# A change to a kernel

A Trainium2 kernel in raw Bass. Each change is traced through the code before it is run; then its result is given, and at the end why.

## The inputs

From the reference program:

~~~python
kernel_name = 'mk_xattn_ffn_d1_seqx_r4_8fc46e'
~~~

The reference program's inputs, by name, type and shape:

~~~text
x: float32 [16, 256, 256]
ctx_1024: float32 [16, 256, 256]
L0_xattn_Wq: float32 [256, 256]
L0_xattn_bq: float32 [256]
L0_xattn_Wk: float32 [256, 256]
L0_xattn_bk: float32 [256]
L0_xattn_Wv: float32 [256, 256]
L0_xattn_bv: float32 [256]
L0_xattn_Wo: float32 [256, 256]
L0_xattn_bo: float32 [256]
L0_ffn_router_w: float32 [8, 256]
L0_ffn_router_b: float32 [8]
L0_ffn_expert_w: float32 [8, 256, 256]
L0_ffn_expert_b: float32 [8, 256]
~~~

## The kernel

This version passes the check below. Parts that the changes do not touch are left out, as marked.

~~~python
import concourse.bass as bass
from concourse import mybir
from contextlib import ExitStack
import numpy as np
F32 = mybir.dt.float32
BF16 = mybir.dt.bfloat16
I32 = mybir.dt.int32
ALU = mybir.AluOpType
ACT = mybir.ActivationFunctionType
AX = mybir.AxisListType
P = 128
D = 256
S = 256
H = 16
HD = D // H
DT = D // P
TT = S // P
HT = H // DT
NSLOT = 6
Q_PART = (0, 0, 0, 1, 1, 2)
K_PART = (0, 1, 2, 0, 1, 0)
MROW = NSLOT * HD
STACK = MROW + 3
VW = 32
SCALE = HD ** -0.5
EPS = 1e-5
E = 8
NBANK = 3
RING = 8
ROW = D + 4
# ... lines 31 to 36 stand in the diff
         ("a", -1), ("t1", 2), ("o0", -1), ("m0", 1), ("o1", -1), ("c", -2), ("v", 1))
ORDER = [name for name, _ in SMALL]
BANK = dict(zip(ORDER, (0, 1, 2, 0, 1, 2, 0, 1, 2, 0, 2, 1, 0, 2)))
READ_BY = {"q0": ("q_moved", 2, 1), "q1": ("q_moved", 2, 2), "k": ("k_moved", 1, 1), "v": ("v_moved", 1, 1),
# ... lines 41 to 44 left out
class Batch:
    def __init__(self, i, c, per=2):
        self.i, self.c, self.per = i, c, per
    def __add__(self, n):
        return Batch(self.i, self.c + n, self.per)
    @property
    def fixed(self):
        return isinstance(self.i, int)
    def times(self, a, b=0):
        k = a * self.c + b
        assert k >= 0 and (self.fixed or not b or k > 0)
        return k if self.fixed else self.i * (self.per * a) + k
    @property
    def par(self):
        return self.c % self.per
    def half(self, a, b=0):
        k = a * (self.c // self.per) + b
        assert k >= 0 and (self.fixed or not b or k > 0)
        return k if self.fixed else self.i * a + k
    def after(self, n):
        assert self.fixed or self.c >= n
        return self.c >= n
    def is_(self, n):
# ... lines 68 to 74 stand in the diff
    DR = D + E
    REGION = (NT + 1) * P
    R_DESC, R_TILE, R_SLOT, R_BASE, R_ROW, R_TRI = np.cumsum([0, E, NT, NS, E, NS]).tolist()
    with ExitStack() as ctx:
        def sb(name, shape, dt=F32):
            return ctx.enter_context(nc.sbuf_tensor(name, shape, dt))
        def pb(name):
            return ctx.enter_context(nc.psum_tensor(name, [P, 512], F32))
        def sem(name):
            return ctx.enter_context(nc.semaphore(name))
# ... lines 85 to 91 stand in the diff
        ident_b = sb("ident_b", [P, P], BF16)
        powers = sb("powers", [P, TT])
# ... lines 94 to 99 left out
        rstd1 = sb("rstd1", [P, 2, TT])
        flat = sb("flat", [P, 2, TT, D])
        by_cos = sb("by_cos", [P, TT, D])
        by_sin = sb("by_sin", [P, TT, D])
        roped = [sb(f"roped{p}", [P, 2, TT, D]) for p in range(2)]
        part = [sb(f"part{t}", [P, 2, 3, S], BF16) for t in range(DT)]
        rest = sb("rest", [P, 2, S])
        stack = [sb(f"stack{p}", [P, H, 2, S], BF16) for p in range(2)]
        v_ext = [sb(f"v_ext{p}", [P, TT, H, VW]) for p in range(2)]
# ... lines 109 to 114 left out
        rden = sb("rden", [P, TT, H])
        normed = sb("normed", [P, TT, D])
# ... lines 117 to 124 stand in the diff
        ids = sb("ids", [P, NT])
        logit = sb("logit", [P, NT, E])
        row = [sb(f"row{p}", [P, TT, ROW]) for p in range(2)]
# ... lines 128 to 130 left out
        logits = sb("logits", [P, TT, E])
# ... lines 132 to 139 left out
        base = sb("base", [P, E])
        place = sb("place", [P, TT, E])
        slot_f = sb("slot_f", [P, TT])
        slot_i = [sb(f"slot_i{p}", [P, TT], I32) for p in range(2)]
        count = sb("count", [P, E])
# ... lines 145 to 152 stand in the diff
        start_i = sb("start_i", [P, NS], I32)
        sorted_x = [sb(f"sorted_x{n}", [P, ROW]) for n in range(USETS)]
        sorted_t = [sb(f"sorted_t{n}", [P, DT, P]) for n in range(TBANK)]
        index = [sb(f"index{n}", [P, 1], I32) for n in range(USETS)]
# ... lines 157 to 161 left out
        ps_st = [pb(f"ps_st{n}") for n in range(2)]
        ps_sm = [pb(f"ps_sm{n}") for n in range(2)]
        ps_pv = pb("ps_pv")
# ... lines 165 to 171 stand in the diff
                 "part0_made", "part1_made", "part2_made", "max_split", "rden_done", "w_mean", "w_centred", "stats2", "ve2_done",
                 "rstd2_done", "router_made", "router_ready", "routed", "exps_done", "tri_made", "counted", "e_in",
                 "table_in", "planned", "padded", "e_normed", "e_turned", "e_moved", "e_made", "e_biased", "e_done", "waited"]
# ... lines 175 to 183 left out
        by_expert = nc.dram_tensor("by_expert", [E * REGION + (E - 1) * P, ROW], F32).ap()
        def no_wait(eng):
            eng.sem_inc(s["waited"], 1)
# ... lines 187 to 206 left out
        def wait_bank_read(eng, b, name):
            n, at = ORDER.index(name), b
            while True:
# ... lines 210 to 216 left out
                of = at + SMALL[n][1]
                if of.real(NB):
# ... lines 219 to 226 stand in the diff
            def load_t(b):
                if not b.real(NB):
                    return
                if b.after(2):
                    sp.wait_ge(s["q_made"], b.times(2, -2))
                    sp.wait_ge(s["k_made"], b.times(1, -1))
                sp.dma_start(xt[b.par][:], x_t[bass.ds(b.times(1), 1)].rearrange("b p t s -> p (b t) s")).then_inc(xt_in[b.par], 16)
                sp.dma_start(ct[b.par][:], ctx_t[bass.ds(b.times(1), 1)].rearrange("b p t s -> p (b t) s")).then_inc(ct_in[b.par], 16)
            def load_v(b):
                if not b.real(NB):
                    return
                if b.after(2):
                    sp.wait_ge(s["v_made"], b.times(1, -1))
                sp.dma_start(cv[b.par][:], ctx_t[bass.ds(b.times(1), 1)].rearrange("b p t s -> p (b t) s")).then_inc(cv_in[b.par], 16)
            def fill_stack(b, t):
                if not b.real(NB):
                    return
                sp.wait_ge(s["part2_made"], b.times(2, t + 1))
                no_wait(sp)
                if b.after(2):
                    sp.wait_ge(s["scores_t"], b.times(H, -2 * H + HT * (t + 1)))
                both = part[t][:].rearrange("p a n s -> p (a n) s")
                for slot in range(NSLOT):
                    first, second = Q_PART[slot], 3 + K_PART[slot]
                    sp.dma_start(stack[b.par][HD * slot:HD * (slot + 1), HT * t:HT * (t + 1)],
                                 both[:, first:second + 1:second - first]).then_inc(stack_in[b.par][t], 16)
            def fill_max(b, t):
                if not b.real(NB):
# ... lines 255 to 274 stand in the diff
                if b.is_(-2):
                    sp.dma_start(table[:], route).then_inc(s["table_in"], 16)
                    sp.dma_start(ids[:], token_ids).then_inc(s["table_in"], 16)
                if b.is_(0):
                    for e_sb, e in ((w_e, expert_t), (b_e, expert_b.partition_broadcast(P))):
# ... lines 280 to 298 stand in the diff
                start = sp.value_load(start_i[0:1, bass.ds(j.times(1), 1)], min_val=0, max_val=E * REGION + (E - 2) * P)
                if j.after(USETS):
                    sp.wait_ge(s["e_done"], j.times(1, 1 - USETS))
                    no_wait(sp)
                sp.dma_start(sorted_x[j.par][:], by_expert[bass.ds(start, P)]).then_inc(sorted_in[j.par], 16)
            sorted_steps(sp, load_sorted)
            for n in range(USETS):
                sp.wait_ge(out_done[n], 16 * len(range(n, NS, USETS)))
# ... lines 307 to 330 stand in the diff
                    last = mm(ps_x[BANK[f"q{n}"]][:, 0:DR], xt[b.par][:, t, P * n:P * (n + 1)], w_q[:, t],
                              start=t == 0, stop=t == DT - 1)
                last.then_inc(s["q_made"], 1)
            def project_kv(b, step, name, n, src, w, arrived, made):
# ... lines 335 to 340 stand in the diff
                    last = mm(ps_x[BANK[name]][:, D * n:D * (n + 1)], src[b.par][:, t, P * n:P * (n + 1)], w[:, t],
                              start=t == 0, stop=t == DT - 1)
                if n == TT - 1:
                    last.then_inc(s[made], 1)
# ... lines 345 to 350 stand in the diff
                for qk in range(2):
                    for n in range(TT):
                        last = nc.tensor.transpose(bank[:, S * qk + P * n:S * qk + P * (n + 1)],
                                                   roped[b.par][:, qk, n, P * t:P * (t + 1)], ident[:])
                last.then_inc(s["turned"], 1)
            def turn_max(b, step, t):
                if not b.real(NB):
                    return
                pe.wait_ge(s["max_split"], b.times(8, 4 * (t + 1)))
                wait_bank_read(pe, step, f"m{t}")
                bank = ps_x[BANK[f"m{t}"]][:].bitcast(BF16)
                for n in range(TT):
                    last = nc.tensor.transpose(bank[0:3 * HT, P * n:P * (n + 1)],
                                               mpart[:, t, n].rearrange("p a h -> p (a h)"), ident_b[:])
                last.then_inc(s["max_turned"], 1)
# ... lines 366 to 371 stand in the diff
                    pe.wait_ge(s["exp_done"], b.times(H, h - 1))
                for n in range(TT):
                    last = mm(ps_st[h % 2][:, S * n:S * (n + 1)], stack[b.par][0:STACK, h, 1, P * n:P * (n + 1)],
                              stack[b.par][0:STACK, h, 0, :], start=True, stop=True)
                last.then_inc(s["scores_t"], 1)
            def score(b, h):
# ... lines 378 to 381 left out
                if h >= 2 or b.after(1):
                    pe.wait_ge(s["max_done"], b.times(H, h - 1))
                for n in range(TT):
                    last = mm(ps_sm[h % 2][:, S * n:S * (n + 1)], stack[b.par][0:MROW, h, 0, P * n:P * (n + 1)],
                              stack[b.par][0:MROW, h, 1, :], start=True, stop=True)
                last.then_inc(s["scores"], 1)
            def prob_v(b, g):
                if not b.real(NB):
                    return
                pe.wait_ge(s["exp_done"], b.times(H, 4 * g + 4))
                if g == 0:
                    pe.wait_ge(s["v_moved"], b.times(1, 1))
                if g % 2 == 0 and (g or b.after(1)):
                    pe.wait_ge(s["pv_moved"], b.times(2, g // 2))
                for n in range(TT):
                    for j in range(4):
                        h = 4 * g + j
                        last = mm(ps_pv[32 * j:32 * (j + 1), S * (g % 2):S * (g % 2 + 1)], v_ext[b.par][:, n, h, :],
                                  prob[h % RING][:, n, :], start=n == 0, stop=n == TT - 1)
                last.then_inc(s["pv_done"], 1)
            def turn_heads(b, n):
# ... lines 403 to 406 left out
                for g in range(4):
                    last = nc.tensor.transpose(ps_x[BANK[f"n{n}"]][:, P * g:P * (g + 1)], heads_t[:, g, P * n:P * (n + 1)], ident[:])
                last.then_inc(s["heads_turned"], 1)
            def turn_normed(b):
# ... lines 411 to 414 left out
                for t in range(DT):
                    for n in range(TT):
                        last = nc.tensor.transpose(ps_x[BANK["a"]][:, S * t + P * n:S * t + P * (n + 1)],
                                                   normed[:, n, P * t:P * (t + 1)], ident[:])
                last.then_inc(s["normed_turned"], 1)
            def project_out(b, n):
                if not b.real(NB):
                    return
                if n == 0:
                    pe.wait_ge(s["normed_moved"], b.times(1, 1))
                    if b.is_(0):
                        pe.wait_ge(s["router_ready"], 3)
                wait_bank_read(pe, b + 1, f"o{n}")
                for t in range(DT):
                    last = mm(ps_x[BANK[f"o{n}"]][:, 0:DR], normed_t[:, t, P * n:P * (n + 1)], w_o[:, t],
                              start=t == 0, stop=t == DT - 1)
                last.then_inc(s["projected"], 1)
            def count_chosen(b):
# ... lines 433 to 444 left out
                mm(bank[:, 2 * E:3 * E], ones_b[:], ch[1], start=False, stop=True).then_inc(s["counted"], 1)
            def step(b):
                def k_of(n):
                    project_kv(b + 3, b, "k", n, ct, w_k, ct_in, "k_made")
                def v_of(n):
                    project_kv(b + 1, b, "v", n, cv, w_v, cv_in, "v_made")
                small = {
# ... lines 452 to 458 stand in the diff
                    7: lambda: k_of(0),
                    8: lambda: k_of(1),
# ... lines 461 to 468 left out
                for h in range(H):
                    score_t(b, h)
                    score(b + 1, h)
# ... lines 472 to 478 stand in the diff
                    return
                pe.wait_ge(s["e_normed"], j.times(1, 1))
                if j.after(TBANK):
                    pe.wait_ge(s["e_moved"], j.times(1, 1 - TBANK))
                n = j.par % TBANK
                for t in range(DT):
                    last = nc.tensor.transpose(ps_turn[n][:, P * t:P * (t + 1)], sorted_n[n][:, P * t:P * (t + 1)], ident[:])
                last.then_inc(s["e_turned"], 1)
            def expert(j):
# ... lines 488 to 494 left out
                for t in range(DT):
                    last = mm(ps_made[n][:, 0:D], sorted_t[n][:, t], w_e[:, t, bass.ds(e, 1)].rearrange("p e d -> p (e d)"),
                              start=t == 0, stop=t == DT - 1)
                last.then_inc(s["e_made"], 1)
            sorted_steps(pe, lambda j: (turn_sorted(j), expert(j + -1)))
        @block.scalar
        def _(act):
            def exp(b, h):
                if not b.real(NB):
                    return
                act.wait_ge(s["scores_t"], b.times(H, h + 1))
# ... lines 506 to 576 left out
            def move_turned(j):
# ... lines 578 to 583 left out
                nc.scalar.copy(sorted_t[n][:].rearrange("p t s -> p (t s)"), ps_turn[n][:, 0:D]).then_inc(s["e_moved"], 1)
            normalise(Batch(0, 0, USETS))
            sorted_steps(act, lambda j: (normalise(j + 1), move_turned(j)))
# ... lines 587 to 606 stand in the diff
                dve.wait_ge(s["scores"], b.times(H, h + 1))
                if h % HT == 0 and b.after(1):
# ... lines 609 to 611 left out
            def split_max(b, t, n):
                if not b.real(NB):
                    return
                if n == 0:
                    dve.wait_ge(s["max_done"], b.times(H, HT * (t + 1)))
                    if b.after(1):
                        dve.wait_ge(s["max_turned"], b.times(2, t - 1))
                    op = v.tensor_copy(mpart[:, t, :, 0], nmax[:, t])
                else:
                    dve.wait_ge(s["max_split"], b.times(8, 4 * t + n))
                    if n == 1:
                        op = v.tensor_tensor(nrest[:], nmax[:, t], mpart[:, t, :, 0], ALU.subtract)
                    elif n == 2:
                        op = v.tensor_copy(mpart[:, t, :, 1], nrest[:])
                    else:
                        op = v.tensor_tensor(mpart[:, t, :, 2], nrest[:], mpart[:, t, :, 1], ALU.subtract)
                op.then_inc(s["max_split"], 1)
            def stats1(b, n):
                if not b.real(NB):
                    return
                if n == 0 and b.is_(0):
                    dve.wait_ge(s["x_in0"], 16)
                if n == 0 and b.is_(2):
                    dve.wait_ge(s["x_in1"], 16)
                v.bn_stats(bn1[:, n], resid[:, bass.ds(b.times(TT, n), 1)].rearrange("p a d -> p (a d)")).then_inc(s["stats1"], 1)
# ... lines 637 to 643 left out
            def variance1_eps(b):
# ... lines 645 to 649 left out
                v.tensor_scalar(ve1[:, b.par], mv1[:, :, 1], EPS, None, ALU.add).then_inc(s["ve1_done"], 1)
            def move_q(b, n):
                if not b.real(NB):
                    return
# ... lines 654 to 662 stand in the diff
            def move_k(b):
                if not b.real(NB):
                    return
                dve.wait_ge(s["k_made"], b.times(1, 1))
# ... lines 667 to 673 stand in the diff
                dve.wait_ge(s["v_made"], b.times(1, 1))
# ... lines 675 to 681 stand in the diff
                    return
                dve.wait_ge(s["part0_made"], b.times(2, t + 1))
                if t or b.after(1):
                    dve.wait_ge(s["part2_made"], b.times(2, t))
                v.tensor_tensor(rest[:], ps_x[BANK[f"t{t}"]][:].rearrange("p (a s) -> p a s", a=2),
                                part[t][:, :, 0], ALU.subtract).then_inc(s["rest_made"], 1)
            def invert_sums(b, n):
# ... lines 689 to 692 left out
                v.reciprocal(rden[:, n], pv[:, :, HD]).then_inc(s["rden_done"], 1)
            def norm_heads(b, n):
# ... lines 695 to 700 left out
                v.tensor_tensor(normed[:, n].rearrange("p (h e) -> p h e", h=H), pv[:, :, 0:HD],
                                rden[:, n].unsqueeze(2).to_broadcast([P, H, HD]), ALU.mult).then_inc(s["heads_normed"], 1)
            def add_attn(b, n):
# ... lines 704 to 706 left out
                if n == 0:
                    dve.wait_ge(s["bo_added"], b.times(1, 1))
                    dve.wait_ge(s["q_moved"], b.times(2, 2))
# ... lines 710 to 713 left out
                v.tensor_tensor(row[b.par][:, n, 0:D], ps_x[BANK[f"o{n}"]][:, 0:D], resid[:, tile].rearrange("p a d -> p (a d)"),
                                ALU.add).then_inc(s["attn_added"], 1)
            def stats2(b, n):
# ... lines 717 to 719 left out
                v.bn_stats(bn2[:, n], row[b.par][:, n, 0:D]).then_inc(s["stats2"], 1)
# ... lines 721 to 727 left out
            def variance2_eps(b):
# ... lines 729 to 731 left out
                v.tensor_scalar(ve2[:], mv2[:, :, 1], EPS, None, ALU.add).then_inc(s["ve2_done"], 1)
            def per_tile(a):
                return a.unsqueeze(2).to_broadcast([P, TT, E])
            def each_tile(a):
                return a.unsqueeze(1).to_broadcast([P, TT, E])
            def route(b, n):
                if not b.real(NB):
                    return
                r = row[b.par]
                psum = ps_x[BANK["c"]]
                if n:
                    dve.wait_ge(s["routed"], b.times(ROUTE_OPS, n))
                if n == 0:
                    dve.wait_ge(s["rstd2_done"], b.times(1, 1))
                    op = v.tensor_tensor(logits[:], logits[:], per_tile(r[:, :, C_RSTD]), ALU.mult)
# ... lines 747 to 753 stand in the diff
                    op = v.tensor_tensor(less[:], logits[:], per_tile(top[:]), ALU.subtract)
                elif n == 5:
                    op = v.scalar_tensor_tensor(mark[:], less[:], 0.0, each_tile(table[:, R_DESC:R_DESC + E]),
                                                ALU.is_equal, ALU.mult)
                elif n == 6:
                    op = v.tensor_reduce(first[:], mark[:], AX.X, ALU.max)
                elif n == 7:
                    op = v.tensor_tensor(chosen[:], mark[:], per_tile(first[:]), ALU.is_equal)
                elif n == 8:
                    dve.wait_ge(s["exps_done"], b.times(1, 1))
                    op = v.tensor_reduce(top[:], prob_e[:], AX.X, ALU.add)
                elif n == 9:
                    op = v.reciprocal(r[:, :, C_WEIGHT], top[:])
                elif n == 10:
                    dve.wait_ge(s["counted"], b.times(1, 1))
                    op = v.tensor_tensor(place[:], psum[:, 0:TT * E].rearrange("p (n e) -> p n e", n=TT), each_tile(base[:]), ALU.add)
                elif n == 11:
                    op = v.tensor_tensor(base[:], psum[:, TT * E:(TT + 1) * E], base[:], ALU.add)
                elif n == 12:
                    op = v.tensor_tensor(place[:], place[:], chosen[:], ALU.mult)
                elif n == 13:
                    op = v.tensor_reduce(slot_f[:], place[:], AX.X, ALU.add)
                else:
                    op = v.tensor_copy(slot_i[b.par][:], slot_f[:])
                op.then_inc(s["routed"], 1)
# ... lines 779 to 782 left out
            def step(b):
                if b.is_(-3):
                    for n in range(TT):
# ... lines 786 to 791 stand in the diff
                    v.tensor_copy(base[:], table[:, R_BASE:R_BASE + E]).then_inc(s["tri_made"], 1)
                other = {
# ... lines 794 to 806 stand in the diff
                    13: lambda: (add_attn(b + -1, 1), number(b + -1)),
                    14: lambda: (stats2(b + -1, 0), route(b + -2, 10), stats2(b + -1, 1), route(b + -2, 11)),
                    15: lambda: (route(b + -2, 12), variance2(b + -1), route(b + -2, 13), split_max(b + 1, 1, 0),
# ... lines 810 to 817 left out
            def then(op):
                made[0] += 1
                op.then_inc(s["routed"], 1)
                dve.wait_ge(s["routed"], made[0])
            def per_expert(a, n):
# ... lines 823 to 841 stand in the diff
                e = dve.value_load(expert_i[0:1, bass.ds(j.times(1), 1)], min_val=0, max_val=E - 1)
# ... lines 843 to 846 left out
                v.tensor_tensor(sorted_y[n], ps_made[n][:, 0:D], b_e[:, bass.ds(e, 1)].rearrange("p e d -> p (e d)"),
                                ALU.add).then_inc(s["e_biased"], 1)
            def finish(j):
# ... lines 850 to 856 left out
                v.scalar_tensor_tensor(done[j.par], sorted_y[j.par % TBANK], x_in[:, C_WEIGHT:C_WEIGHT + 1], x_in[:, 0:D],
                                       ALU.mult, ALU.add).then_inc(s["e_done"], 1)
            sorted_steps(dve, lambda j: (add_bias(j), finish(j + -1)))
# ... lines 860 to 871 stand in the diff
                pool.wait_ge(s["ve1_done"], b.times(1, 1))
                if b.after(2):
                    pool.wait_ge(s["q_moved"], b.times(2, -2))
                g.tensor_tensor(rstd1[:, b.par], ve1[:, b.par], powers[:], ALU.pow).then_inc(s["rstd1_done"], 1)
            def rstd2_of(b):
# ... lines 877 to 879 left out
                g.tensor_tensor(row[b.par][:, :, C_RSTD], ve2[:], powers[:], ALU.pow).then_inc(s["rstd2_done"], 1)
            def scatter(b):
# ... lines 882 to 885 left out
                for n in range(TT):
                    g.indirect_dma_start(out=by_expert, out_offset=bass.IndirectOffsetOnAxis(ap=slot_i[b.par][:, n:n + 1], axis=0),
                                         in_=row[b.par][:, n], in_offset=None).then_inc(scattered[b.par], 16)
# ... lines 889 to 931 stand in the diff
                scatter(b + -2)
# ... lines 933 to 942 left out
def rope_table():
    freq = (1.0 / np.float32(10000.0) ** (np.arange(0, HD, 2, dtype=np.float32) / np.float32(HD))).astype(np.float32)
    angle = np.arange(S, dtype=np.float32)[:, None] * freq[None]
    angle = np.concatenate([angle, angle], -1)
    cos, sin = np.cos(angle), np.sin(angle)
    sin[:, :HD // 2] *= -1
    t = np.stack([cos, sin]).astype(np.float32)
    t = np.broadcast_to(t[:, :, None, :, None], (2, S, DT, HD, HT)).reshape(2, TT, P, D)
# ... lines 951 to 957 stand in the diff
def pad_rows(nt):
    pads = np.zeros((out_rows(nt) - nt * P, ROW), np.float32)
    pads[:, C_ID] = np.arange(nt * P, out_rows(nt))
    return pads
def laid_out(inputs):
# ... lines 963 to 965 left out
    def by_dim(w):
        return w.reshape(-1, DT, HT, HD).transpose(0, 1, 3, 2).reshape(w.shape)
    p = "L0_xattn_"
# ... lines 969 to 977 stand in the diff
    }.items()}
# ... lines 979 to 989 left out
~~~

## The check

Each version is built for the chip and then run in the instruction-level simulator with its race detector on. The run must end, and the outputs must be finite and agree with the reference within bounds. A version can fail by a data race, a semaphore race, a deadlock, NaN or inf, wrong values, a read of memory that it has not written, or a refusal by the build. The simulator fills memory that was never written with NaN and refuses most reads of bytes that still belong to an earlier tile.

## Change 1, to the kernel above

~~~diff
--- before.py
+++ after.py
@@ -31,6 +31,8 @@
 C_RSTD, C_SHIFT, C_WEIGHT, C_ID = range(D, ROW)
 ROUTE_OPS = 15
 R_LESS, R_CHOSEN, R_COUNTED = 5, 8, 12
+PAIR_OF_ONES = float(np.array([0x3F803F80], np.uint32).view(np.float32)[0])
+ROPE_VECTOR = 2
 USETS = 9
 TBANK = 3
 SMALL = (("t0", 2), ("q0", 3), ("q1", 3), ("m1", 0), ("n0", -1), ("n1", -1), ("k", 3),
@@ -68,7 +70,7 @@
         return self.fixed and self.c == n
     def real(self, n):
         return not self.fixed or 0 <= self.c < n
-def attention_moe(nc, x, x_t, ctx_t, wq, wk, wv, wo, wo_n, bq, bk, bv, bo, rope, router_t, router_b, expert_t, expert_b,
+def attention_moe(nc, x, x_t, ctx_t, wq, wk, wv, wo, wo_n, bias, bo_by_row, rope, expert_t, expert_b,
                   route, pads, token_ids, out, NB):
     NT = NB * TT
     NS = NT + E - 1
@@ -85,7 +87,9 @@
         resid = sb("resid", [P, NB * TT, D])
         w_q, w_o = (sb(n, [P, DT, DR]) for n in ("w_q", "w_o"))
         w_k, w_v = (sb(n, [P, DT, D]) for n in ("w_k", "w_v"))
-        b_q, b_k, b_v, b_o = (sb(n, [P, D]) for n in ("b_q", "b_k", "b_v", "b_o"))
+        biases = sb("biases", [P, 4 * D + E])
+        b_q, b_k, b_v, b_o = (biases[:, D * n:D * (n + 1)] for n in range(4))
+        b_r = biases[:, 4 * D:]
         cos_sin = sb("cos_sin", [P, 2, TT, D])
         avg = sb("avg", [P, P])
         ident = sb("ident", [P, P])
@@ -117,8 +121,8 @@
         normed_t = sb("normed_t", [P, DT, S])
         w_on = normed_t
         bo_col = normed
+        bo_row = sb("bo_row", [P, DT])
         bo_r = sb("bo_r", [P, E])
-        b_r = sb("b_r", [P, E])
         table = sb("table", [P, R_TRI + P])
         w_e = sb("w_e", [P, DT, E, D])
         b_e = sb("b_e", [P, E, D])
@@ -145,8 +149,8 @@
         tiles_cmp = sb("tiles_cmp", [P, E, NS])
         tiles_of = sb("tiles_of", [P, E])
         tiles_end = sb("tiles_end", [P, E])
+        lead = sb("lead", [P, E + 1])
         hop = sb("hop", [P, E])
-        pad_i = sb("pad_i", [P, E], I32)
         expert_f = sb("expert_f", [P, NS])
         expert_i = sb("expert_i", [P, NS], I32)
         start_f = sb("start_f", [P, NS])
@@ -165,7 +169,7 @@
         ps_x = [pb(f"ps_x{n}") for n in range(NBANK)]
         ps_turn = [ps_st[0], ps_st[1], ps_sm[0]]
         ps_made = [ps_sm[1], ps_pv, ps_x[2]]
-        names = ["consts", "ident_made", "w_in", "x_in0", "x_in1", "q_moved", "k_moved", "v_moved", "rest_made", "max_moved", "heads_normed",
+        names = ["consts", "avg_made", "powers_made", "ident_made", "wq_in", "wk_in", "wv_in", "wo_in", "bias_in", "rope_in", "x_in0", "x_in1", "q_moved", "k_moved", "v_moved", "rest_made", "max_moved", "heads_normed",
                  "normed_moved", "attn_added", "q_made", "k_made", "v_made", "turned", "max_turned", "heads_turned",
                  "normed_turned", "projected", "scores_t", "scores", "exp_done", "max_done", "pv_done",
                  "pv_moved", "stats1", "ve1_done", "rstd1_done", "bo_added", "rope_cos", "rope_sin", "rope_done",
@@ -219,8 +223,30 @@
                     who, per, place = READ_BY[ORDER[n]]
                     eng.wait_ge(s[who], of.times(per, place))
                     return
+        def rotate(eng, ve, b, qk):
+            if not b.real(NB):
+                return
+            if b.is_(0) and qk == 0 or b.is_(ROPE_VECTOR) and qk == 0:
+                eng.wait_ge(s["rope_in"], 16)
+            if qk == 0:
+                eng.wait_ge(s["q_moved"], b.times(2, 2))
+            else:
+                eng.wait_ge(s["k_moved"], b.times(1, 1))
+            k = 2 * qk
+            if qk or b.after(1):
+                eng.wait_ge(s["rope_done"], b.times(2, qk))
+            ve.tensor_tensor(by_cos[:], flat[:, qk], cos_sin[:, 0], ALU.mult).then_inc(s["rope_cos"], 1)
+            src = flat[:, qk].rearrange("p n (t a c) -> p (n t) a c", t=DT, a=2)
+            sin = cos_sin[:, 1].rearrange("p n (t a c) -> p (n t) a c", t=DT, a=2)
+            dst = by_sin[:].rearrange("p n (t a c) -> p (n t) a c", t=DT, a=2)
+            for a in range(2):
+                ve.tensor_tensor(dst[:, :, a], src[:, :, 1 - a], sin[:, :, a], ALU.mult).then_inc(s["rope_sin"], 1)
+            eng.wait_ge(s["rope_cos"], b.times(2, qk + 1))
+            eng.wait_ge(s["rope_sin"], b.times(4, k + 2))
+            if qk == 0 and b.after(2):
+                eng.wait_ge(s["turned"], b.times(2, -2))
+            ve.tensor_tensor(roped[b.par][:, qk], by_cos[:], by_sin[:], ALU.add).then_inc(s["rope_done"], 1)
         x_v = x.rearrange("b (t p) d -> p (b t) d", p=P)
-        NW = 13
         block = ctx.enter_context(nc.Block())
         @block.sync
         def _(sp):
@@ -255,20 +281,22 @@
                     return
                 sp.wait_ge(s["max_moved"], b.times(2, t + 1))
                 sp.dma_start(stack[b.par][MROW:STACK, HT * t:HT * (t + 1), 0], mrows[:, t]).then_inc(mrow_in[b.par][t], 16)
-            for w_sb, w in ((w_q, wq), (w_k, wk), (w_v, wv), (w_o, wo)):
-                sp.dma_start(w_sb[:, :, 0:D], w.rearrange("(t p) e -> p t e", p=P)).then_inc(s["w_in"], 16)
+            def by_row(w):
+                return w.rearrange("(t p) e -> p t e", p=P)
+            sp.dma_start(w_q[:], by_row(wq)).then_inc(s["wq_in"], 16)
             load_t(Batch(0, 0))
-            sp.dma_start(w_q[:, :, D:], router_t.rearrange("(t p) e -> p t e", p=P)).then_inc(s["w_in"], 16)
-            sp.dma_start(w_on[:], wo_n.rearrange("(t p) e -> p t e", p=P)).then_inc(s["w_in"], 16)
-            sp.dma_start(bo_col[:, :, 0:1], bo.rearrange("(t p a) -> p t a", p=P, a=1),
-                         allow_slow_non_contiguous=True).then_inc(s["w_in"], 16)
-            for w_sb, w in ((b_q, bq), (b_k, bk), (b_v, bv), (b_o, bo), (b_r, router_b)):
-                sp.dma_start(w_sb[:], w.partition_broadcast(P)).then_inc(s["w_in"], 16)
-            sp.dma_start(cos_sin[:], rope).then_inc(s["w_in"], 16)
+            sp.dma_start(w_k[:], by_row(wk)).then_inc(s["wk_in"], 16)
             sp.dma_start(resid[:, 0:2 * TT], x_v[:, 0:2 * TT]).then_inc(s["x_in0"], 16)
-            sp.wait_ge(s["consts"], 8)
+            sp.dma_start(biases[:], bias.partition_broadcast(P)).then_inc(s["bias_in"], 16)
+            sp.dma_start(w_on[:], by_row(wo_n)).then_inc(s["wo_in"], 16)
+            sp.dma_start(bo_row[:], bo_by_row).then_inc(s["wo_in"], 16)
+            sp.dma_start(cos_sin[:], rope).then_inc(s["rope_in"], 16)
+            load_t(Batch(0, 1))
+            sp.dma_start(w_v[:], by_row(wv)).then_inc(s["wv_in"], 16)
+            sp.dma_start(w_o[:, :, 0:D], by_row(wo)).then_inc(s["wo_in"], 16)
             def step(b):
-                load_t(b + 4)
+                if not b.is_(-3):
+                    load_t(b + 4)
                 load_v(b + 2)
                 if b.is_(-3):
                     sp.dma_start(resid[:, 2 * TT:], x_v[:, 2 * TT:]).then_inc(s["x_in1"], 16)
@@ -280,19 +308,17 @@
                         sp.dma_start(e_sb[:], e).then_inc(s["e_in"], 16)
                 if b.is_(1):
                     sp.dma_start(by_expert[E * REGION:], pads[E * P:]).then_inc(s["padded"], 16)
+                    sp.dma_start(by_expert[0:E * REGION].rearrange("(e r) c -> e r c", e=E)[:, 0:P],
+                                 pads[0:E * P].rearrange("(e r) c -> e r c", e=E)).then_inc(s["padded"], 16)
                 fill_stack(b + 1, 1)
                 fill_max(b, 1)
                 fill_stack(b + 2, 0)
                 fill_max(b + 1, 0)
             steps(sp, step)
-            sp.wait_ge(s["planned"], 1)
-            for e in range(E):
-                end = sp.value_load(pad_i[0:1, e:e + 1], min_val=0, max_val=E * REGION - P)
-                sp.dma_start(by_expert[bass.ds(end, P)], pads[e * P:(e + 1) * P]).then_inc(s["padded"], 16)
-            sp.wait_ge(s["planned"], 3)
+            sp.wait_ge(s["planned"], 2)
             for p in range(2):
                 sp.wait_ge(scattered[p], 16 * TT * (NB // 2))
-            sp.wait_ge(s["padded"], 16 * (E + 1))
+            sp.wait_ge(s["padded"], 16 * 2)
             def load_sorted(j):
                 if not j.real(NS):
                     return
@@ -307,24 +333,28 @@
         @block.tensor
         def _(pe):
             mm = nc.tensor.matmul
-            pe.wait_ge(s["w_in"], 16 * NW)
-            pe.wait_ge(s["consts"], 8)
-            pe.wait_ge(s["ident_made"], 4)
+            pe.wait_ge(s["wq_in"], 16)
+            pe.wait_ge(s["avg_made"], 1)
             for t in range(DT):
                 last = mm(ps_pv[:, 0:DR], avg[:], w_q[:, t], start=t == 0, stop=t == DT - 1)
             last.then_inc(s["w_mean"], 1)
-            pe.wait_ge(s["w_centred"], DT)
-            for m in range(DT):
+            def fold_router(b):
+                if not b.is_(-3):
+                    return
+                pe.wait_ge(s["wo_in"], 16 * 3)
+                for m in range(DT):
+                    for t in range(DT):
+                        mm(ps_st[0][:, E * m:E * (m + 1)], w_on[:, t, P * m:P * (m + 1)], w_q[:, t, D:], start=t == 0, stop=t == DT - 1)
+                pe.wait_ge(s["router_ready"], 1)
                 for t in range(DT):
-                    mm(ps_st[0][:, E * m:E * (m + 1)], w_on[:, t, P * m:P * (m + 1)], w_q[:, t, D:], start=t == 0, stop=t == DT - 1)
-            pe.wait_ge(s["router_ready"], 1)
-            for t in range(DT):
-                last = mm(ps_st[0][:, E * DT:E * (DT + 1)], bo_col[:, t, 0:P], w_q[:, t, D:], start=t == 0, stop=t == DT - 1)
-            last.then_inc(s["router_made"], 1)
+                    last = mm(ps_st[0][:, E * DT:E * (DT + 1)], bo_col[:, t, 0:P], w_q[:, t, D:], start=t == 0, stop=t == DT - 1)
+                last.then_inc(s["router_made"], 1)
             def project_q(b, n):
                 if not b.real(NB):
                     return
                 if n == 0:
+                    if b.is_(0):
+                        pe.wait_ge(s["w_centred"], DT)
                     pe.wait_ge(xt_in[b.par], b.half(16, 16))
                 wait_bank_read(pe, b + -3, f"q{n}")
                 for t in range(DT):
@@ -335,6 +365,8 @@
                 if not b.real(NB):
                     return
                 if n == 0:
+                    if b.is_(0):
+                        pe.wait_ge(s["wk_in" if name == "k" else "wv_in"], 16)
                     pe.wait_ge(arrived[b.par], b.half(16, 16))
                     wait_bank_read(pe, step, name)
                 for t in range(DT):
@@ -345,6 +377,8 @@
             def turn(b, t):
                 if not b.real(NB):
                     return
+                if b.is_(0) and t == 0:
+                    pe.wait_ge(s["ident_made"], 4)
                 pe.wait_ge(s["rope_done"], b.times(2, 2))
                 wait_bank_read(pe, b + -2, f"t{t}")
                 bank = ps_x[BANK[f"t{t}"]]
@@ -366,6 +400,8 @@
             def score_t(b, h):
                 if not b.real(NB):
                     return
+                if h == 0 and b.is_(0):
+                    pe.wait_ge(s["consts"], 6)
                 if h % HT == 0:
                     pe.wait_ge(mrow_in[b.par][h // HT], b.half(16, 16))
                 if h >= 2 or b.after(1):
@@ -452,7 +488,7 @@
                     0: lambda: turn(b + 2, 0),
                     1: lambda: prob_v(b + -1, 3),
                     2: lambda: project_q(b + 3, 0),
-                    3: lambda: (project_q(b + 3, 1), turn_max(b, b, 1)),
+                    3: lambda: (project_q(b + 3, 1), fold_router(b), turn_max(b, b, 1)),
                     4: lambda: turn_heads(b + -1, 0),
                     5: lambda: turn_heads(b + -1, 1),
                     6: lambda: prob_v(b, 0),
@@ -472,7 +508,7 @@
                     if h in small:
                         small[h]()
             steps(pe, step)
-            pe.wait_ge(s["planned"], 2)
+            pe.wait_ge(s["planned"], 1)
             pe.wait_ge(s["e_in"], 16 * 2)
             def turn_sorted(j):
                 if not j.real(NS):
@@ -587,20 +623,22 @@
         @block.vector
         def _(dve):
             v = nc.vector
-            v.memset(avg[:], 1.0 / D).then_inc(s["consts"], 1)
-            v.memset(powers[:], -0.5).then_inc(s["consts"], 1)
-            for p in range(2):
-                v.memset(v_ext[p][:, :, :, HD:HD + 1], 1.0).then_inc(s["consts"], 1)
-                v.memset(v_ext[p][:, :, :, HD + 1:], 0.0).then_inc(s["consts"], 1)
-                v.memset(stack[p][MROW:P], 1.0).then_inc(s["consts"], 1)
+            v.memset(avg[:], 1.0 / D).then_inc(s["avg_made"], 1)
             v.memset(ones_b[:], 1.0).then_inc(s["tri_made"], 1)
             dve.wait_ge(s["w_mean"], 1)
             for t in range(DT):
                 v.tensor_tensor(w_q[:, t], w_q[:, t], ps_pv[:, 0:DR], ALU.subtract).then_inc(s["w_centred"], 1)
-            v.tensor_copy(bo_col[:, :, 1:P], bo_col[:, :, 0:1].to_broadcast([P, DT, P - 1])).then_inc(s["router_ready"], 1)
-            dve.wait_ge(s["router_made"], 1)
-            v.tensor_copy(w_o[:, :, D:], ps_st[0][:, 0:E * DT].rearrange("p (t e) -> p t e", t=DT)).then_inc(s["router_ready"], 1)
-            v.tensor_copy(bo_r[:], ps_st[0][:, E * DT:E * (DT + 1)]).then_inc(s["router_ready"], 1)
+            dve.wait_ge(s["wo_in"], 16 * 3)
+            v.tensor_copy(bo_col[:, :, 0:P], bo_row[:].unsqueeze(2).to_broadcast([P, DT, P])).then_inc(s["router_ready"], 1)
+            def move_router(b):
+                if not b.is_(-3):
+                    return
+                dve.wait_ge(s["router_made"], 1)
+                v.tensor_copy(w_o[:, :, D:], ps_st[0][:, 0:E * DT].rearrange("p (t e) -> p t e", t=DT)).then_inc(s["router_ready"], 1)
+                v.tensor_copy(bo_r[:], ps_st[0][:, E * DT:E * (DT + 1)]).then_inc(s["router_ready"], 1)
+            def early_rotate(b, qk):
+                if b.fixed and b.c < ROPE_VECTOR:
+                    rotate(dve, v, b, qk)
             def take_max(b, h):
                 if not b.real(NB):
                     return
@@ -654,9 +692,12 @@
                 dve.wait_ge(s["q_made"], b.times(2, n + 1))
                 if n == 0:
                     dve.wait_ge(s["rstd1_done"], b.times(1, 1))
+                    if b.is_(0):
+                        dve.wait_ge(s["bias_in"], 16)
+                        dve.wait_ge(s["router_ready"], 3)
                     if b.after(1):
                         dve.wait_ge(s["rope_sin"], b.times(4, -2))
-                v.scalar_tensor_tensor(flat[:, 0, n], ps_x[BANK[f"q{n}"]][:, 0:D], rstd1[:, b.par, n:n + 1], b_q[:],
+                v.scalar_tensor_tensor(flat[:, 0, n], ps_x[BANK[f"q{n}"]][:, 0:D], rstd1[:, b.par, n:n + 1], b_q,
                                        ALU.mult, ALU.add)
                 v.tensor_tensor(logit[:, bass.ds(b.times(TT, n), 1)].rearrange("p a e -> p (a e)"),
                                 ps_x[BANK[f"q{n}"]][:, D:DR], bo_r[:], ALU.add).then_inc(s["q_moved"], 1)
@@ -667,7 +708,7 @@
                 if b.after(1):
                     dve.wait_ge(s["rope_sin"], b.times(4))
                 v.tensor_tensor(flat[:, 1], ps_x[BANK["k"]][:].rearrange("p (n e) -> p n e", n=TT),
-                                b_k[:].unsqueeze(1).to_broadcast([P, TT, D]), ALU.add).then_inc(s["k_moved"], 1)
+                                b_k.unsqueeze(1).to_broadcast([P, TT, D]), ALU.add).then_inc(s["k_moved"], 1)
             def move_v(b):
                 if not b.real(NB):
                     return
@@ -675,7 +716,7 @@
                 if b.after(2):
                     dve.wait_ge(s["pv_done"], b.times(4, -4))
                 v.tensor_tensor(v_ext[b.par][:, :, :, 0:HD], ps_x[BANK["v"]][:].rearrange("p (n h e) -> p n h e", n=TT, h=H),
-                                b_v[:].rearrange("p (h e) -> p h e", h=H).unsqueeze(1).to_broadcast([P, TT, H, HD]),
+                                b_v.rearrange("p (h e) -> p h e", h=H).unsqueeze(1).to_broadcast([P, TT, H, HD]),
                                 ALU.add).then_inc(s["v_moved"], 1)
             def rest_of(b, t):
                 if not b.real(NB):
@@ -747,7 +788,7 @@
                 elif n == 1:
                     op = v.scalar_tensor_tensor(r[:, :, C_SHIFT], mv2[:, :, 0], -1.0, r[:, :, C_RSTD], ALU.mult, ALU.mult)
                 elif n == 2:
-                    op = v.tensor_tensor(logits[:], logits[:], each_tile(b_r[:]), ALU.add)
+                    op = v.tensor_tensor(logits[:], logits[:], each_tile(b_r), ALU.add)
                 elif n == 3:
                     op = v.tensor_reduce(top[:], logits[:], AX.X, ALU.max)
                 elif n == 4:
@@ -786,6 +827,9 @@
                         stats1(Batch(0, 0), n)
                     variance1(Batch(0, 0))
                     variance1_eps(Batch(0, 0))
+                if b.is_(-2):
+                    for p in range(2):
+                        v.memset(stack[p][MROW:P, :, 1].bitcast(F32), PAIR_OF_ONES).then_inc(s["consts"], 1)
                 if b.is_(-1):
                     dve.wait_ge(s["table_in"], 16 * 2)
                     v.tensor_copy(tri_b[:], table[:, R_TRI:R_TRI + P]).then_inc(s["tri_made"], 1)
@@ -794,13 +838,14 @@
                     0: lambda: (split_max(b, 1, 1), move_v(b)),
                     1: lambda: (split_max(b, 1, 2), stats1(b + 4, 0)),
                     2: lambda: (split_max(b, 1, 3), rest_of(b + 2, 0), route(b + -2, 0)),
-                    3: lambda: (move_q(b + 3, 0), route(b + -2, 1), route(b + -2, 2)),
-                    4: lambda: (move_q(b + 3, 1), route(b + -2, 3)),
+                    3: lambda: (move_router(b), move_q(b + 3, 0), route(b + -2, 1), route(b + -2, 2)),
+                    4: lambda: (move_q(b + 3, 1), early_rotate(b + 3, 0), route(b + -2, 3)),
                     5: lambda: (stats1(b + 4, 1), invert_sums(b + -1, 0), route(b + -2, 4)),
                     6: lambda: (norm_heads(b + -1, 0), invert_sums(b + -1, 1), route(b + -2, 5)),
                     7: lambda: (variance1(b + 4), norm_heads(b + -1, 1), route(b + -2, 6)),
                     8: lambda: (variance1_eps(b + 4), split_max(b + 1, 0, 0), route(b + -2, 7)),
-                    9: lambda: (split_max(b + 1, 0, 1), move_k(b + 3), split_max(b + 1, 0, 2)),
+                    9: lambda: (split_max(b + 1, 0, 1), move_k(b + 3), early_rotate(b + 3, 1),
+                                split_max(b + 1, 0, 2)),
                     10: lambda: (split_max(b + 1, 0, 3), route(b + -2, 8)),
                     11: lambda: (rest_of(b + 2, 1), route(b + -2, 9)),
                     12: lambda: add_attn(b + -1, 0),
@@ -823,19 +868,21 @@
                 return a.unsqueeze(2).to_broadcast([P, E, n])
             def each_expert(lo, n):
                 return table[:, lo:lo + n].unsqueeze(1).to_broadcast([P, E, n])
-            v.tensor_copy(pad_i[:], base[:]).then_inc(s["planned"], 1)
             then(v.tensor_tensor(count[:], base[:], table[:, R_BASE:R_BASE + E], ALU.subtract))
             then(v.tensor_tensor(tiles_cmp[:, :, 0:NT], per_expert(count[:], NT), each_expert(R_TILE, NT), ALU.is_gt))
             then(v.tensor_reduce(tiles_of[:], tiles_cmp[:, :, 0:NT], AX.X, ALU.add))
             then(v.tensor_tensor_scan(tiles_end[:], tiles_of[:], tiles_of[:], 0.0, ALU.add, ALU.bypass))
-            then(v.tensor_scalar(hop[:], tiles_of[:], -float(P), float(REGION), ALU.mult, ALU.add))
+            then(v.scalar_tensor_tensor(lead[:, 0:E], tiles_end[:], -float(P), base[:], ALU.mult, ALU.add))
+            then(v.tensor_scalar(lead[:, E:E + 1], tiles_end[:, E - 1:E], -float(P), float(E * REGION), ALU.mult, ALU.add))
+            then(v.tensor_tensor(hop[:], lead[:, 1:E + 1], lead[:, 0:E], ALU.subtract))
             then(v.tensor_tensor(tiles_cmp[:], per_expert(tiles_end[:], NS), each_expert(R_SLOT, NS), ALU.is_le))
             then(v.tensor_reduce(expert_f[:], tiles_cmp[:].rearrange("p e n -> p n e"), AX.X, ALU.add))
             v.tensor_scalar(expert_i[:], expert_f[:], float(E - 1), None, ALU.min).then_inc(s["planned"], 1)
             then(v.tensor_tensor(tiles_cmp[:], tiles_cmp[:], per_expert(hop[:], NS), ALU.mult))
             then(v.tensor_reduce(start_f[:], tiles_cmp[:].rearrange("p e n -> p n e"), AX.X, ALU.add))
-            v.tensor_tensor(start_i[:], start_f[:], table[:, R_ROW:R_ROW + NS], ALU.add).then_inc(s["planned"], 1)
-            dve.wait_ge(s["planned"], 2)
+            v.scalar_tensor_tensor(start_i[:], start_f[:], lead[:, 0:1], table[:, R_ROW:R_ROW + NS],
+                                   ALU.add, ALU.add).then_inc(s["planned"], 1)
+            dve.wait_ge(s["planned"], 1)
             def add_bias(j):
                 if not j.real(NS):
                     return
@@ -860,12 +907,16 @@
         @block.gpsimd
         def _(pool):
             g = nc.gpsimd
+            g.memset(powers[:], -0.5).then_inc(s["powers_made"], 1)
             for m in (ident, ident_b):
                 g.memset(m[:], 0.0).then_inc(s["ident_made"], 1)
             pool.wait_ge(s["ident_made"], 2)
             for m in (ident, ident_b):
                 g.affine_select(out=m[:], in_=m[:], compare_op=ALU.not_equal, fill=1.0, base=0,
                                 pattern=[[-1, P]], channel_multiplier=1).then_inc(s["ident_made"], 1)
+            for p in range(2):
+                g.memset(v_ext[p][:, :, :, HD:HD + 1], 1.0).then_inc(s["consts"], 1)
+                g.memset(v_ext[p][:, :, :, HD + 1:], 0.0).then_inc(s["consts"], 1)
             def rstd1_of(b):
                 if not b.real(NB):
                     return
@@ -889,43 +940,24 @@
             def add_bo(b):
                 if not b.real(NB):
                     return
+                if b.is_(0):
+                    pool.wait_ge(s["bias_in"], 16)
                 r = resid[:, bass.ds(b.times(TT), TT)]
-                g.tensor_tensor(r, r, b_o[:].unsqueeze(1).to_broadcast([P, TT, D]), ALU.add).then_inc(s["bo_added"], 1)
-            def rotate(b, qk):
-                if not b.real(NB):
-                    return
-                if qk == 0:
-                    pool.wait_ge(s["q_moved"], b.times(2, 2))
-                else:
-                    pool.wait_ge(s["k_moved"], b.times(1, 1))
-                k = 2 * qk
-                if qk or b.after(1):
-                    pool.wait_ge(s["rope_done"], b.times(2, qk))
-                g.tensor_tensor(by_cos[:], flat[:, qk], cos_sin[:, 0], ALU.mult).then_inc(s["rope_cos"], 1)
-                src = flat[:, qk].rearrange("p n (t a c) -> p (n t) a c", t=DT, a=2)
-                sin = cos_sin[:, 1].rearrange("p n (t a c) -> p (n t) a c", t=DT, a=2)
-                dst = by_sin[:].rearrange("p n (t a c) -> p (n t) a c", t=DT, a=2)
-                for a in range(2):
-                    g.tensor_tensor(dst[:, :, a], src[:, :, 1 - a], sin[:, :, a], ALU.mult).then_inc(s["rope_sin"], 1)
-                pool.wait_ge(s["rope_cos"], b.times(2, qk + 1))
-                pool.wait_ge(s["rope_sin"], b.times(4, k + 2))
-                if qk == 0 and b.after(2):
-                    pool.wait_ge(s["turned"], b.times(2, -2))
-                g.tensor_tensor(roped[b.par][:, qk], by_cos[:], by_sin[:], ALU.add).then_inc(s["rope_done"], 1)
+                g.tensor_tensor(r, r, b_o.unsqueeze(1).to_broadcast([P, TT, D]), ALU.add).then_inc(s["bo_added"], 1)
             def part2(b, t):
                 if not b.real(NB):
                     return
                 pool.wait_ge(s["part1_made"], b.times(2, t + 1))
                 g.tensor_tensor(part[t][:, :, 2], rest[:], part[t][:, :, 1], ALU.subtract).then_inc(s["part2_made"], 1)
-            pool.wait_ge(s["w_in"], 16 * NW)
-            pool.wait_ge(s["consts"], 8)
+            pool.wait_ge(s["powers_made"], 1)
             def step(b):
                 if b.is_(-3):
                     rstd1_of(Batch(0, 0))
                     add_bo(Batch(0, 0))
                 part2(b + 2, 0)
-                rotate(b + 3, 0)
-                rotate(b + 3, 1)
+                if b.after(ROPE_VECTOR - 3):
+                    rotate(pool, g, b + 3, 0)
+                    rotate(pool, g, b + 3, 1)
                 part2(b + 2, 1)
                 rstd1_of(b + 4)
                 add_bo(b + 4)
@@ -951,7 +983,7 @@
     return np.ascontiguousarray(t.transpose(2, 0, 1, 3))
 def route_table(nt):
     ns = nt + E - 1
-    row = np.concatenate([np.arange(E, 0, -1), P * np.arange(nt), np.arange(ns), (nt + 1) * P * np.arange(E), P * np.arange(ns)])
+    row = np.concatenate([np.arange(E, 0, -1), P * np.arange(nt), np.arange(ns), (nt + 1) * P * np.arange(E) + P, P * np.arange(ns)])
     return np.concatenate([np.broadcast_to(row, (P, row.size)), np.triu(np.ones((P, P)), 1)], 1).astype(np.float32)
 def out_rows(nt):
     return (nt + 2 * E - 1) * P
@@ -969,9 +1001,11 @@
     nt = a["x"].shape[0] * TT
     return {k: np.ascontiguousarray(v) for k, v in {
         "x": a["x"], "x_t": transposed(a["x"]), "ctx_t": transposed(a["ctx_1024"]),
-        "wq": by_dim(a[p + "Wq"].T), "wk": by_dim(a[p + "Wk"].T), "wv": a[p + "Wv"].T, "wo": a[p + "Wo"].T,
-        "bq": by_dim(a[p + "bq"][None])[0], "bk": by_dim(a[p + "bk"][None])[0], "bv": a[p + "bv"], "bo": a[p + "bo"],
-        "wo_n": a[p + "Wo"], "rope": rope_table(), "router_t": a["L0_ffn_router_w"].T, "router_b": a["L0_ffn_router_b"],
+        "wq": np.concatenate([by_dim(a[p + "Wq"].T), a["L0_ffn_router_w"].T], 1), "wk": by_dim(a[p + "Wk"].T), "wv": a[p + "Wv"].T, "wo": a[p + "Wo"].T,
+        "bias": np.concatenate([by_dim(a[p + "bq"][None])[0], by_dim(a[p + "bk"][None])[0], a[p + "bv"], a[p + "bo"],
+                                a["L0_ffn_router_b"]]),
+        "bo_by_row": a[p + "bo"].reshape(DT, P).T,
+        "wo_n": a[p + "Wo"], "rope": rope_table(),
         "expert_t": a["L0_ffn_expert_w"].transpose(2, 0, 1).reshape(DT, P, E, D).transpose(1, 0, 2, 3),
         "expert_b": a["L0_ffn_expert_b"], "route": route_table(nt), "pads": pad_rows(nt),
         "token_ids": np.arange(nt * P, dtype=np.float32).reshape(nt, P).T,
~~~

### Trace

1. The hunks in diff order.
- Constants `PAIR_OF_ONES` and `ROPE_VECTOR`; the signature takes one `bias` and `bo_by_row`.
- `biases` [P, 1032] replaces five bias tensors; `bo_row` and `lead` are new; `pad_i` goes.
- Semaphores: `w_in` is split into `wq_in` to `rope_in`; `avg_made` and `powers_made` are new.
- `rotate` becomes shared between engines (`by_cos`, `by_sin`, `roped`, `rope_*`).
- SP: loads reordered, the `consts` wait dropped, `load_t(Batch(0, 1))` hoisted, region pads written statically.
- PE: narrower waits; `fold_router` moves to step -3 (`ps_st[0]`).
- DVE: stack memset halved and bitcast, `move_router`, `early_rotate`, new start arithmetic.
- Pool: `powers` and `v_ext` memsets; rotation only from batch 2.
- Host: `R_BASE` shifted by P, inputs concatenated.

2. Start-up loads. `w_q[:]` is [P, 2, 264], and `wq` is 256 + 8 = 264 columns wide, so the shapes agree. PE waits `wq_in` 16 and `avg_made` 1 before the mean. DVE subtracts after `w_mean`, and `project_q(0,0)` waits `w_centred` 2. `wo_in` receives exactly three DMAs (`w_on`, `bo_row`, `w_o`), and both waiters ask for 48, the full total. The Trainium skill warns that a partial count proves nothing about DMAs sharing a semaphore; no partial wait is used here. `padded` has two DMAs and is waited at 32.

3. Are the biases covered? `b_q`, `b_k`, `b_v` and `b_r` are read on DVE, first in `move_q(0,0)` behind `bias_in` 16; `move_k`, `move_v` and `route` follow it. `b_o` is read on Pool behind its own `bias_in` wait. The slices 0, 256, 512, 768 and 1024 match the concatenation order q, k, v, o, router. `wk_in` and `wv_in` are waited when the projected batch is 0. Closed.

4. `fold_router`, step -3, PE at h=3. It runs after both `project_q(0, ...)` calls, then waits `wo_in` 48 and `router_ready` 1. DVE gives that 1 from the `bo_col` copy before its steps begin. PE raises `router_made`; DVE's slot 3 calls `move_router` ahead of `move_q(0,0)`. Could this cycle? PE needs nothing from `move_q` before `router_made`: q0 and q1 occupy banks 1 and 2, each in first use. No cycle. The three small groups in `ps_st[0]` finish one after another, so each start clears only the bits of finished groups.

5. Reuse afterwards. `score_t(0,0)` overwrites `ps_st[0]` at step 0. It waits `mrow_in`, which follows `max_moved` and DVE's maxima of step -1, all later than `move_router` on DVE's in-order queue. `bo_col` is `normed`, rewritten by DVE only after `router_made` was waited. `bo_r` is read after `dve.wait_ge(s["router_ready"], 3)`. PE reads `w_o[:, :, D:]` after its own wait for 3.

6. Stack ones. Formerly rows 96 to 127 of both halves were set; now only half 1 is. `score_t` reads rows 0 to 98 of half 1 as weights and of half 0 as moving data. Half 0 rows 96 to 98 come from `fill_max`; rows 99 and up are never read. `score` stops at `MROW` = 96. The memset covers `stack[p][MROW:P, :, 1].bitcast(F32)`: 256 contiguous bf16 become 128 words, and the row step 512 and start 256 are even. 0x3F803F80 is an ordinary fp32 value, exact through a Python float, and gives bf16 1.0 twice. SP's dropped `consts` wait protected half 0 from a memset that no longer touches it. `fill_stack` writes rows 0 to 95 only.

7. `consts` count: 2 on DVE at step -2 and 4 on Pool make 6. PE waits 6 at `score_t(0,0)`, before any `prob_v`. The wait is on the total, so which engine arrives first does not matter. `move_v` writes columns 0:HD, disjoint from the Pool memsets.

8. Rotation on DVE, batch 0. Slot 4 follows `move_q(0,1)`, so `q_moved` is 2; `rope_in` is waited. Cos and the two sin operations raise `rope_cos` to 1 and `rope_sin` to 2, both waited before the add, so the same-engine read after write is fenced as the Trainium skill demands. `rope_done` becomes 1. Slot 9, after `move_k(0)`, waits `rope_done` 1, then cos 2 and sin 4; `rope_done` becomes 2. Batch 1: `move_q(1,0)` waits `rope_sin` 2 and `move_k(1)` waits 4, already reached. `rope_done` ends at 4.

9. Handover to Pool, batch 2, step -1. `b.after(-1)` is true there. Pool waits `rope_in`, `q_moved` 6, `rope_done` 4. Can Pool's increments meet a DVE wait early? Pool's first cos increment comes after `rope_done` 4, hence after every DVE rotation and its waits. `roped[0]` is rewritten after `turned` 2, batch 0's two turns. DVE's `move_q(2,0)` needs `rope_sin` 6 and `move_k(2)` needs 8, both from DVE. For batch 3 they need 10 and 12, which Pool supplies. No semaphore race.

10. Deadlock check. PE step -2 `turn(0,0)` waits `rope_done` 2, produced by DVE in step -3. Pool step -2 runs `part2(0,0)`, `part2(0,1)`, `rstd1_of(2)`; the turn chain needs none of Pool's later work. At step -1 Pool's rotation needs DVE slots 4 and 9. DVE before those needs `part0_made` and `part2_made` 2, which step -2 produced. It drains. `load_t(1)` is issued once, since step -3 skips it. `rstd1_of(0)` follows `powers_made`.

11. Expert regions. The base is now e*REGION + P, with REGION = (NT+1)*P, so at most NT*P tokens end at (e+1)*REGION. Static pads fill rows e*REGION to e*REGION + P - 1, disjoint from scatter rows. The final `base[e]` is the region's token end. Tile s of expert e should start at base[e] - P*(tiles_end[e] - s) = `lead[e]` + P*s. `hop` is the difference of neighbouring leads, and the sum over `tiles_end <= s` telescopes; adding `lead[:, 0:1]` and `R_ROW` gives exactly this.

12. Extremes. With count 1, the tile starts at e*REGION + 2 and includes 126 + 1 = 127 rows before the base end, that is 126 pads from row 2 and...

13. Correction of 12: base end is e*REGION + 129, start e*REGION + 1; 127 pad rows and one token, all written. Count 128 starts at e*REGION + P. Unused slots start at E*REGION + P*(s - total). As total is at least NT and s at most NT+E-2, the start is at most E*REGION + (E-2)*P, the `max_val`, and the read ends at the tensor's end. Pad ids are distinct: (2E-1)*P rows.

14. Planning order. `lead`, `hop`, `tiles_cmp` each pass through `then`, which waits. `planned` 1 is `expert_i` and 2 is `start_i`, one engine in order. PE and DVE read `expert_i` after 1; SP reads `start_i` after 2 and loads after `scattered` and `padded` 32. The pad DMA has contiguous 260-word rows and runs beside scatter to disjoint rows.

15. Weighing. No printed access is unordered. Space growth is about a hundred bytes, and the new operands are ordinary SBUF ones. The riskiest change is the shared rotation buffers at batch 2, closed by `eng.wait_ge(s["rope_done"], b.times(2, qk))`. What remains is how the omitted lines use the renamed semaphores, and the strided bitcast. The forecast is that the version passes.

Verdict before the run: it passes the check (chance of passing: 86 in 100).

### Result

The version passed the check.

## Why change 1 passed

A near version failed with a data race:

~~~text
RaceCondition: Serialization hazard (Pool instruction with Q7 core 6 writing SBUF partitions 96-111 then Pool instruction with Q7 core 0 writing SBUF partitions 96-111): the earlier instruction is Pool instruction #10 and engine Pool is only synchronized with Pool instructions through #7 when the current instruction issues; two Q7 cores both reading, or both writing, the same 16 SBUF partitions at the same time can corrupt data and hang the Pool engine (seen on trn2 hardware). Make the Pool engine wait for the earlier instruction's completion before it issues the current one.
Earlier instruction:
[cut]
~~~

From that version to this one (the hunks that bear on the fault; 4 others are left out):

~~~diff
--- before.py
+++ after.py
@@ -402,5 +402,5 @@
                     return
                 if h == 0 and b.is_(0):
-                    pe.wait_ge(s["consts"], 7)
+                    pe.wait_ge(s["consts"], 6)
                 if h % HT == 0:
                     pe.wait_ge(mrow_in[b.par][h // HT], b.half(16, 16))
@@ -827,4 +828,7 @@
                     variance1(Batch(0, 0))
                     variance1_eps(Batch(0, 0))
+                if b.is_(-2):
+                    for p in range(2):
+                        v.memset(stack[p][MROW:P, :, 1].bitcast(F32), PAIR_OF_ONES).then_inc(s["consts"], 1)
                 if b.is_(-1):
                     dve.wait_ge(s["table_in"], 16 * 2)
@@ -912,5 +916,4 @@
                                 pattern=[[-1, P]], channel_multiplier=1).then_inc(s["ident_made"], 1)
             for p in range(2):
-                g.memset(stack[p][MROW:P, :, 1].bitcast(F32), PAIR_OF_ONES).then_inc(s["consts"], 1)
                 g.memset(v_ext[p][:, :, :, HD:HD + 1], 1.0).then_inc(s["consts"], 1)
                 g.memset(v_ext[p][:, :, :, HD + 1:], 0.0).then_inc(s["consts"], 1)
~~~

The easiest place to break was the memset of the stack's ones, whose operand starts at partition 96. In the near version Pool ran `g.memset(stack[p][MROW:P, :, 1].bitcast(F32), PAIR_OF_ONES)`. With cores counted from the start partition, core 0 writes 96-111 there, while in an instruction starting at partition 0 core 6 writes them. Nothing waited between that memset and its neighbours.

The message names "Q7 core 6" then "Q7 core 0", with Pool synchronized only through #7. Likely #7 is the second `ident_made` memset, covered by `pool.wait_ge(s["ident_made"], 2)`. Then #10 is likely the second `affine_select`, directly ahead of the `stack[0]` memset.

This version runs the memset on DVE, as `v.memset(...)` at `b.is_(-2)`, so every printed Pool compute operand starts at partition 0 and each core keeps its own partitions. The kernel before the change also had it on DVE. PE waits for all six increments (two DVE, four Pool) with `pe.wait_ge(s["consts"], 6)`.

On a chip. No chip run of this version is shown, and a pass in the simulator leaves that open.

The trace in hindsight. Steps 6 and 7 came nearest: they checked the memset's bytes, readers and count of 6, but no step tested start partitions on Pool or its unfenced neighbours. Steps 8 to 10 close the shared rotation, step 11 the start arithmetic.

Step 12 is false: "starts at e*REGION + 2"; the start is e*REGION + 1, as step 13 corrects. Step 15 is false: "about a hundred bytes"; by shape, `bo_row` adds 8, `lead` 36, `pad_i` removes 32, and `biases` equals the five old tensors, so 12 bytes per partition. Step 10 is inexact where it says that step -2 produced what DVE needs: in step -1 `rest_of(1, 0)` waits for `part0_made` 3, which batch 1's first turn brings in step -1; `part2_made` 2 does come from step -2.

Step 5 assumes where `take_max` is called, in left-out lines. The pass settles the doubts of step 15, the bitcast and the omitted lines, for the simulator only.

To carry over. When memsets move between Vector and Pool, check each Pool operand's start partition against its unwaited neighbours on Pool: a start of 96 beside a start of 0 puts different Q7 cores on the same 16 partitions.
